# A change to a kernel

A Trainium2 kernel in Tile for eight cores. Each change is traced through the code before it is run; then its result is given, and at the end why.

## The inputs

From the reference program:

~~~python
kernel_name = 'mk_conv_preact_d2_conv_nchw32_r4_3a4aba'
~~~

The reference program's inputs, by name, type and shape, before any split over the cores:

~~~text
x: bfloat16 [8, 32, 128, 128]
L0_conv_weight: bfloat16 [32, 32, 3, 3]
L0_conv_bias: bfloat16 [32]
L1_conv_weight1: bfloat16 [32, 32, 36]
L1_conv_weight2: bfloat16 [32, 32, 36]
~~~

## The kernel

This version passes the check below.

~~~python
from contextlib import ExitStack
import numpy as np
from concourse import mybir
import concourse.bass as bass
from concourse.libnrt import PhysicalAddress, get_dma_mask_from_physical, logical_to_physical_core_id
A = mybir.AluOpType
AF = mybir.ActivationFunctionType
X = mybir.AxisListType.X
BF = mybir.dt.bfloat16
F32 = mybir.dt.float32
F16 = mybir.dt.float16
EPS = 1e-5
TAPS = [
    ((1, 1), [(0, 1.0)]),
    ((1, 2), [(15, 0.0317460335791111), (22, 0.9682539701461792)]),
    ((1, 0), [(18, 0.01587301678955555), (19, 0.01587301678955555), (25, 0.4841269850730896), (26, 0.4841269850730896)]),
    ((2, 1), [(16, 0.007936508394777775), (17, 0.02380952425301075), (23, 0.2420634925365448), (24, 0.726190447807312)]),
    ((0, 1), [(20, 0.02380952425301075), (21, 0.007936508394777775), (27, 0.726190447807312), (28, 0.2420634925365448)]),
]
def input_shard_spec():
    return {}
def _consts():
    k = np.arange(128)
    mg1 = (k[:, None] // 2 == k[None] // 2) / 16.0
    mg2 = ((k[:, None] % 32) // 2 == (k[None] % 32) // 2) / (64.0 * 512)
    mi2 = (k[:, None] % 32 == k[None] % 32) / (32.0 * 512)
    return np.concatenate([mg1, mg2, mi2], 1).astype(np.float32)
def kernel(tc, ins, outs):
    nc = tc.nc
    x, w0, b0, w1, w2 = (ins[k] for k in ("x", "L0_conv_weight", "L0_conv_bias", "L1_conv_weight1", "L1_conv_weight2"))
    o = outs[0]
    V, S, G, PE = nc.vector, nc.scalar, nc.gpsimd, nc.tensor
    ET = mybir.EngineType
    cn = nc.inline_tensor(_consts())
    with ExitStack() as es:
        sb = es.enter_context(tc.sbuf_pool(name="sb", bufs=1))
        tp = es.enter_context(tc.sbuf_pool(name="tp", bufs=2))
        t4 = es.enter_context(tc.sbuf_pool(name="t4", bufs=4))
        pc = es.enter_context(tc.tile_pool(name="pc", bufs=8, space=bass.MemoryType.PSUM))
        def T(shape, dt, name):
            return sb.tile(shape, dt, name=name)
        def bank():
            return pc.tile([128, 512], F32, name="pc")
        pid = nc.sync.partition_id()
        prev = (pid + 7) % 8
        nxt = (pid + 1) % 8
        es.enter_context(tc.manual_schedule(engines={ET.PE, ET.DVE, ET.Activation, ET.Pool, ET.SP}))
        al1 = T([128, 8, 2, 4], F32, "al1")
        alg = [T([128, 8, 4, 2], F32, f"alg{s}") for s in range(2)]
        ali = [T([128, 8, 4, 6], F32, f"ali{s}") for s in range(2)]
        alj = [T([128, 8, 4, 2], F32, f"alj{s}") for s in range(2)]
        rb = [T([128, 8, 4, 512], BF, f"rb{s}") for s in range(2)]
        ob = [T([128, 4, 512], BF, f"ob{s}") for s in range(2)]
        bufs = [al1[:]] + [t[:] for l in (alg, ali, alj, rb) for t in l]
        cc = es.enter_context(tc.collective(replica_groups=[list(range(8))], shared_outs=bufs, sems=35))
        sem = list(cc.sems)
        wn0 = T([32, 32, 9], BF, "wn0")
        wn = T([64, 32, 36], BF, "wn")
        bn = T([32, 1], BF, "bn")
        cst = T([128, 384], F32, "cst")
        S.dma_start(out=wn0[:], in_=w0.rearrange("o i a b -> o i (a b)"))
        S.dma_start(out=bn[:], in_=b0.rearrange("(o u) -> o u", u=1))
        S.dma_start(out=cst[:], in_=cn[:, :])
        mg1, mg2, mi2 = (cst[:, 128 * i:128 * i + 128] for i in range(3))
        xq = [T([128, 22, 128], BF, f"xq{s}") for s in range(2)]
        xr = [T([128, 4, 8, 128], BF, f"xr{s}") for s in range(2)]
        xvs = [x[4 * s:4 * s + 4].rearrange("b c h w -> (b c) h w") for s in range(2)]
        xps = [x[4 * s:4 * s + 4].rearrange("b c h w -> c b h w") for s in range(2)]
        for s in range(2):
            nc.sync.dma_start(out=xq[s][:, 3:19, :], in_=xvs[s][:, bass.ds(pid * 16, 16), :])
        for s in range(2):
            nc.sync.dma_start(out=xq[s][:, 0:3, :], in_=xvs[s][:, bass.ds(prev * 16 + 13, 3), :])
            nc.sync.dma_start(out=xq[s][:, 19:22, :], in_=xvs[s][:, bass.ds(nxt * 16, 3), :])
            if s == 0:
                nc.sync.dma_start(out=wn[0:32], in_=w1[:, :, :])
                nc.sync.dma_start(out=wn[32:64], in_=w2[:, :, :])
        def load_xr(after):
            for s in range(2):
                d, xp = xr[s], xps[s]
                for n, (dst, src) in enumerate((
                        (d[0:32, :, 2:8, :], xp[:, :, bass.ds(pid * 16, 6), :]),
                        (d[32:64], xp[:, :, bass.ds(pid * 16 + 2, 8), :]),
                        (d[64:96], xp[:, :, bass.ds(pid * 16 + 6, 8), :]),
                        (d[96:128, :, 0:6, :], xp[:, :, bass.ds(pid * 16 + 10, 6), :]),
                        (d[0:32, :, 0:2, :], xp[:, :, bass.ds(prev * 16 + 14, 2), :]),
                        (d[96:128, :, 6:8, :], xp[:, :, bass.ds(nxt * 16, 2), :]))):
                    i = nc.sync.dma_start(out=dst, in_=src)
                    if s == 0 and n == 0:
                        tc.add_manual_dep(i.ins, after.ins.name, mybir.DependencyInfo(mybir.DependencyClass.Sync, mybir.DependencyReason.DATA), reason="the small exchange goes ahead of these loads")
        epsb = T([128, 1], F32, "epsb")
        G.memset(epsb[:], EPS)
        warm = T([128, 1], F32, "warm")
        S.activation(warm[:], epsb[:], AF.Sqrt)
        ones = T([128, 128], F32, "ones")
        G.memset(ones[:], 1.0)
        ident = T([128, 128], F32, "ident")
        G.affine_select(out=ident[:], in_=ones[:], pattern=[[-1, 128]], base=0, channel_multiplier=1, compare_op=A.is_equal, fill=0.0)
        idb = T([128, 128], BF, "idb")
        G.tensor_copy(idb[:], ident[:])
        idh = T([32, 32], F16, "idh")
        G.tensor_copy(idh[:], ident[0:32, 0:32])
        sel = T([32, 4, 32], F32, "sel")
        G.tensor_copy(sel[:], ident[0:32, 0:32].unsqueeze(1).to_broadcast([32, 4, 32]))
        c1536 = T([128, 1], F32, "c1536")
        G.memset(c1536[:], 1536.0)
        zero = T([128, 64], F32, "zero")
        G.memset(zero[:], 0.0)
        Q = [T([128, 22, 130], F16, f"q{s}") for s in range(2)]
        Y = [T([128, 4, 8, 130], BF, f"y{s}") for s in range(2)]
        C1 = [T([128, 18, 130], BF, f"c1_{s}") for s in range(2)]
        RL = [T([128, 18, 130], BF, f"rl{s}") for s in range(2)]
        C2 = [T([128, 4, 512], BF, f"c2_{s}") for s in range(2)]
        for s in range(2):
            G.memset(Q[s][:, :, 0:130:129], 1536.0)
            G.memset(RL[s][:, :, 0:130:129], 0.0)
        sw1 = T([32, 1], F32, "sw1")
        V.tensor_reduce(out=sw1[:], in_=wn0[:].rearrange("p a b -> p (a b)"), axis=X, op=A.max, apply_absolute_value=True)
        dsw = T([32, 32], F32, "dsw")
        V.tensor_scalar(out=dsw[:], in0=ident[0:32, 0:32], scalar1=sw1[:], scalar2=None, op0=A.mult)
        psw = bank()
        PE.matmul(psw[:, 0:32], ones[0:32, :], dsw[:], start=True, stop=True)
        swb = T([128, 1], F32, "swb")
        V.reduce_max(out=swb[:], in_=psw[:, 0:32], axis=X)
        isw = T([128, 1], F32, "isw")
        V.reciprocal(out=isw[:], in_=swb[:])
        MAG = 12582912.0
        qf = T([32, 9, 32], F32, "qf")
        qn = T([32, 10, 32], F16, "qn")
        V.tensor_scalar(out=isw[:], in0=isw[:], scalar1=127.0, scalar2=None, op0=A.mult)
        V.tensor_scalar(out=qf[:], in0=wn0[:].rearrange("p i t -> p t i"), scalar1=isw[0:32, :], scalar2=MAG, op0=A.mult, op1=A.add)
        V.tensor_scalar(out=qf[:], in0=qf[:], scalar1=-MAG, scalar2=127.0, op0=A.add, op1=A.min)
        G.tensor_scalar(out=qn[:, 0:9, :], in0=qf[:], scalar1=-127.0, scalar2=None, op0=A.max)
        qs = T([32, 32], F32, "qs")
        V.tensor_reduce(out=qs[:], in_=qn[:, 0:9, :].rearrange("p t i -> p i t"), axis=X, op=A.add)
        V.tensor_scalar(out=qn[:, 9, :], in0=qs[:], scalar1=-1.0, scalar2=None, op0=A.mult)
        off = T([128, 512], F16, "off")
        G.memset(off[:], 1536.0)
        bnf = T([32, 1], F32, "bnf")
        G.tensor_copy(bnf[:], bn[:])
        pbq = bank()
        PE.matmul(pbq[:, 0:1], sel[:].rearrange("p g c -> p (g c)"), bnf[:], start=True, stop=True)
        bcor = T([128, 1], F32, "bcor")
        S.activation(bcor[:], pbq[:, 0:1], AF.Identity)
        pid_g = nc.gpsimd.partition_id()
        mtab = T([128, 2, 8], F32, "mtab")
        G.memset(mtab[:], 1.0)
        G.memset(mtab[:, 0, 0:1], 0.0)
        G.memset(mtab[:, 1, 7:8], 0.0)
        mk = T([128, 2], F32, "mk")
        G.tensor_copy(mk[:], mtab[:, :, bass.ds(pid_g, 1)].rearrange("p a u -> p (a u)"))
        cmk = T([128, 2], F32, "cmk")
        G.tensor_scalar(out=cmk[:], in0=mk[:], scalar1=-1.0, scalar2=1.0, op0=A.mult, op1=A.add)
        cmq = T([128, 2], F32, "cmq")
        G.tensor_scalar(out=cmq[:], in0=cmk[:], scalar1=1536.0, scalar2=None, op0=A.mult)
        st1 = T([128, 2, 4], F32, "st1")
        own = [xq[s][:, 3:19, :].rearrange("p h w -> p (h w)") for s in range(2)]
        for s in range(2):
            f = [tp.tile([128, 1024], BF, name=f"fold{k}") for k in range(2)]
            ops = (A.max, A.min)
            for k in range(2):
                V.tensor_tensor(out=f[k][:], in0=own[s][:, 0:1024], in1=own[s][:, 1024:2048], op=ops[k])
            n = 512
            while n >= 128:
                for k in range(2):
                    V.tensor_tensor(out=f[k][:, 0:n], in0=f[k][:, 0:n], in1=f[k][:, n:2 * n], op=ops[k])
                n //= 2
            V.tensor_reduce(out=st1[:, s, 2:3], in_=f[0][:, 0:128], axis=X, op=A.max)
            V.tensor_reduce(out=st1[:, s, 3:4], in_=f[1][:, 0:128], axis=X, op=A.min)
        V.tensor_scalar(out=st1[:, :, 3], in0=st1[:, :, 3], scalar1=-1.0, scalar2=None, op0=A.mult)
        WL0 = T([128, 10, 32], F16, "WL0")
        WL = [T([128, 5, 32], BF, f"WLd{i}") for i in range(2)]
        junk = T([128, 512], BF, "junk")
        G.memset(junk[:], 0.0)
        def warmup(p, n):
            for _ in range(n):
                PE.matmul(p[:], junk[:, 0:128], junk[:], start=True, stop=True)
        def spread(dst, src, row, e, taps):
            p0 = bank()
            for t in range(taps):
                for g in range(4):
                    PE.matmul(p0[32 * g:32 * g + 32, 32 * t:32 * t + 32], src[row:row + 32, t, :], e, start=True, stop=True)
            S.activation(dst[:].rearrange("p t o -> p (t o)"), p0[:, 0:32 * taps], AF.Identity)
        for s in range(2):
            pf = bank()
            for j in range(16):
                PE.matmul(pf[:, 0:128], own[s][:, 128 * j:128 * j + 128], idb[:], start=j == 0, stop=j == 15)
            jk = tp.tile([128, 2048], BF, name="jk")
            S.activation(jk[:], own[s], AF.Square, scale=float(1.0 / np.sqrt(2048.0)), accum_out=st1[:, s, 1:2])
            fs = tp.tile([128, 128], F32, name="fs")
            S.activation(fs[:], pf[:, 0:128], AF.Identity, scale=1.0 / 2048)
            pm1 = bank()
            PE.matmul(pm1[:, 0:1], fs[:], ones[:, 0:1], start=True, stop=True)
            S.activation(st1[:, s, 0:1], pm1[:, 0:1], AF.Identity)
            if s == 0:
                spread(WL0, qn, 0, idh[:], 10)
        def exch(al, st, k):
            cc.remote_dma_broadcast_einops(al, st, remote_sem=sem[k], repeat="R p f -> S p R f")
            cc.wait_inc(sem[k], 16, acquire=[al])
        def fl(ap):
            return ap.rearrange("p r a b -> p r (a b)")
        exch(fl(al1[:]), st1[:].rearrange("p s k -> p (s k)"), 0)
        acc = T([64, 5, 32], F32, "acc")
        kn = T([64, 5, 32], BF, "kn")
        for n in range(4):
            for t, (_, terms) in enumerate(TAPS):
                if n < len(terms):
                    k, c = terms[n]
                    dst = kn[:, t, :] if n == len(terms) - 1 else acc[:, t, :]
                    if n == 0:
                        V.tensor_scalar(out=dst, in0=wn[:, :, k], scalar1=c, scalar2=None, op0=A.mult)
                    else:
                        V.scalar_tensor_tensor(out=dst, in0=wn[:, :, k], scalar=c, in1=acc[:, t, :], op0=A.mult, op1=A.add)
        def moments(pref, mat, al):
            n, k = al.shape[2], al.shape[3]
            pg = bank()
            PE.matmul(pg[:, 0:8 * n * k], mat, al.rearrange("p r s k -> p (r s k)"), start=True, stop=True)
            mm = T([128, n, 2], F32, pref + "mm")
            V.tensor_reduce(out=mm[:], in_=pg[:, 0:8 * n * k].rearrange("p (r s k) -> p s k r", r=8, s=n)[:, :, 0:2, :], axis=X, op=A.add)
            nv = T([128, n], F32, pref + "nv")
            V.tensor_tensor(out=nv[:], in0=mm[:, :, 0], in1=mm[:, :, 0], op=A.mult)
            V.tensor_tensor(out=nv[:], in0=mm[:, :, 1], in1=nv[:], op=A.subtract)
            sd = T([128, n], F32, pref + "sd")
            S.activation(sd[:], nv[:], AF.Sqrt, bias=epsb[:])
            return mm, sd
        def recip(pref, sd, n):
            r = T([128, n], F32, pref + "r")
            V.reciprocal(out=r[:], in_=sd[:])
            return r
        mx = T([128, 2, 2], F32, "mx")
        mxi = V.tensor_reduce(out=mx[:], in_=al1[:, :, :, 2:4].rearrange("p r s k -> p s k r"), axis=X, op=A.max)
        load_xr(mxi)
        mm1, sd1 = moments("g1", mg1, al1[:])
        mean = mm1[:, :, 0]
        va = T([128, 2], F32, "va")
        vb = T([128, 2], F32, "vb")
        nm = T([128, 2], F32, "nm")
        V.tensor_tensor(out=va[:], in0=mx[:, :, 0], in1=mean, op=A.subtract)
        V.tensor_tensor(out=vb[:], in0=mx[:, :, 1], in1=mean, op=A.add)
        V.tensor_scalar(out=nm[:], in0=mean, scalar1=-1.0, scalar2=None, op0=A.mult)
        V.tensor_tensor(out=va[:], in0=va[:], in1=vb[:], op=A.max)
        r1 = recip("g1", sd1, 2)
        vm = T([128, 1], F32, "vm")
        V.tensor_tensor(out=va[:], in0=va[:], in1=r1[:], op=A.mult)
        V.tensor_tensor(out=vm[:], in0=va[:, 0:1], in1=va[:, 1:2], op=A.max)
        dg = T([128, 128], F32, "dg")
        V.tensor_scalar(out=dg[:], in0=ident[:], scalar1=vm[:], scalar2=None, op0=A.mult)
        pd = bank()
        PE.matmul(pd[:, 0:128], ones[:], dg[:], start=True, stop=True)
        sx = T([128, 1], F32, "sx")
        V.reduce_max(out=sx[:], in_=pd[:, 0:128], axis=X)
        isx = T([128, 1], F32, "isx")
        V.reciprocal(out=isx[:], in_=sx[:])
        qa = T([128, 2], F32, "qa")
        V.tensor_scalar(out=qa[:], in0=r1[:], scalar1=isx[:], scalar2=127.0, op0=A.mult, op1=A.mult)
        qb = T([128, 2], F32, "qb")
        for s in range(2):
            V.scalar_tensor_tensor(out=qb[:, s:s + 1], in0=nm[:, s:s + 1], scalar=qa[:, s:s + 1], in1=c1536[:], op0=A.mult, op1=A.add)
        sc = T([128, 1], F32, "sc")
        V.tensor_scalar(out=sc[:], in0=sx[:], scalar1=swb[:], scalar2=1.0 / 16129.0, op0=A.mult, op1=A.mult)
        for i in range(2):
            spread(WL[i], kn, 32 * i, idb[32 * i:32 * i + 32, 32 * i:32 * i + 32], 5)
        def quant(s):
            def p1(lo, hi, act):
                v, i = Q[s][:, lo:hi, 1:129], xq[s][:, lo:hi, :]
                if act:
                    S.activation(v, i, AF.Identity, scale=qa[:, s:s + 1], bias=qb[:, s:s + 1])
                else:
                    V.tensor_scalar(out=v, in0=i, scalar1=qa[:, s:s + 1], scalar2=qb[:, s:s + 1], op0=A.mult, op1=A.add)
            def p2(lo, hi):
                v = Q[s][:, lo:hi, 1:129]
                V.tensor_scalar(out=v, in0=v, scalar1=1663.0, scalar2=1409.0, op0=A.min, op1=A.max)
            def mask(lo, hi, e):
                v = Q[s][:, lo:hi, 1:129]
                V.tensor_scalar(out=v, in0=v, scalar1=mk[:, e:e + 1], scalar2=cmq[:, e:e + 1], op0=A.mult, op1=A.add)
            if s == 0:
                p1(14, 22, True)
                p1(0, 14, False)
                p2(0, 14)
                mask(0, 3, 0)
                p2(14, 22)
                mask(19, 22, 1)
            else:
                p1(0, 22, True)
                p2(0, 22)
                mask(0, 3, 0)
                mask(19, 22, 1)
        stg = [T([128, 4, 2], F32, f"stg{s}") for s in range(2)]
        def xbias(s, halo):
            for i in range(4):
                v = xr[s][:, i].rearrange("p (a two) w -> p a two w", two=2)[:, 0:4:3] if halo else xr[s][:, i, 2:6, :]
                G.tensor_scalar(out=v, in0=v, scalar1=bcor[:], scalar2=None, op0=A.add)
        def c0_mm(s, halo, warm=0):
            p = [bank() for _ in range(4)]
            warmup(p[0], warm)
            def taps(lo, hi):
                for t in range(lo, hi):
                    dy, dx = t // 3, t % 3
                    for i in range(4):
                        rows = slice(32 * i, 32 * i + 32)
                        for q in range(4):
                            b = 4 * q + dy
                            if t == 9:
                                rhs = off[rows, :]
                            elif halo:
                                rhs = Q[s][rows, b:b + 8, dx:dx + 128].rearrange("p (a two) w -> p a two w", two=2)[:, 0:4:3]
                            else:
                                rhs = Q[s][rows, b + 2:b + 6, dx:dx + 128]
                            PE.matmul(p[i][32 * q:32 * q + 32, :], WL0[rows, t, :], rhs, start=t == 0, stop=t == 9)
            return p, taps
        def c0_own(s, p, i):
            yo = Y[s][:, i, 2:6, 1:129]
            V.scalar_tensor_tensor(out=yo, in0=p[i][:].rearrange("p (a w) -> p a w", w=128), scalar=sc[:], in1=xr[s][:, i, 2:6, :],
                                   op0=A.mult, op1=A.add, accum_out=stg[s][:, i, 0:1])
            jk = t4.tile([128, 4, 128], BF, name="jk4")
            S.activation(jk[:], yo, AF.Square, accum_out=stg[s][:, i, 1:2])
        def c0_exch(s):
            exch(fl(alg[s][:]), stg[s][:].rearrange("p a b -> p (a b)"), 1 + s)
        def c0_halo(s, p):
            for i in range(4):
                for e in range(2):
                    V.scalar_tensor_tensor(out=Y[s][:, i, 6 * e:6 * e + 2, 1:129], in0=p[i][:, 256 * e:256 * e + 256].rearrange("p (a w) -> p a w", w=128),
                                           scalar=sc[:], in1=xr[s][:, i, 6 * e:6 * e + 2, :], op0=A.mult, op1=A.add)
            for e, row in ((0, 1), (1, 6)):
                g = slice(0, 32) if e == 0 else slice(96, 128)
                v = Y[s][g, :, row, 1:129]
                V.tensor_scalar(out=v, in0=v, scalar1=mk[g, e:e + 1], scalar2=None, op0=A.mult)
        W1s = [T([128, 4, 5, 32], BF, f"W1_{s}") for s in range(2)]
        mob = [T([128, 4, 2], BF, f"mob{s}") for s in range(2)]
        def gn2(s):
            mm, sd = moments(f"g2{s}", mg2, alg[s][:])
            G.tensor_tensor(out=Y[s][:, :, :, 0:130:129], in0=zero[:].rearrange("p (i a b) -> p i a b", i=4, b=2),
                            in1=mm[:, :, 0:1].unsqueeze(3).to_broadcast([128, 4, 8, 2]), op=A.add)
            for e in range(2):
                G.tensor_scalar(out=mob[s][:, :, e], in0=mm[:, :, 0], scalar1=cmk[:, e:e + 1], scalar2=None, op0=A.mult)
            r = recip(f"g2{s}", sd, 4)
            for i in range(4):
                if i < 2:
                    V.tensor_scalar(out=W1s[s][:, i], in0=WL[0][:], scalar1=r[:, i:i + 1], scalar2=None, op0=A.mult)
                else:
                    S.activation(W1s[s][:, i], WL[0][:], AF.Identity, scale=r[:, i:i + 1])
        def c1_own(s, warm=0):
            p = [bank() for _ in range(4)]
            warmup(p[0], warm)
            for t, ((dy, dx), _) in enumerate(TAPS):
                for q in range(4):
                    rows = slice(32 * q, 32 * q + 32)
                    for i in range(4):
                        last = t == 4 and q in (1, 2)
                        PE.matmul(p[q][32 * i:32 * i + 32, :], W1s[s][rows, i, t, :], Y[s][rows, i, 1 + dy:5 + dy, dx:dx + 128], start=t == 0, stop=last)
            for i in range(4):
                for q, t, e, c in ((0, 4, 0, 0), (3, 3, 1, 384)):
                    rows = slice(32 * q, 32 * q + 32)
                    PE.matmul(p[q][32 * i:32 * i + 32, c:c + 128], W1s[s][rows, i, t, :], mob[s][rows, i, e:e + 1].to_broadcast([32, 128]), start=False, stop=True)
            return p
        bsi = [T([128, 4, 6], F32, f"bsi{s}") for s in range(2)]
        def c1_post(s, p):
            for q in range(4):
                d = C1[s][:, 1 + 4 * q:5 + 4 * q, 1:129]
                S.activation(d, p[q][:].rearrange("p (a w) -> p a w", w=128), AF.Identity)
                V.bn_stats(out=bsi[s][:, q, :], in_=d)
            exch(fl(ali[s][:]), bsi[s][:].rearrange("p a b -> p (a b)"), 3 + s)
        def c1_halo(s):
            p = [bank() for _ in range(2)]
            for t, ((dy, dx), _) in enumerate(TAPS):
                for e, q, b in ((0, 0, 0), (1, 3, 5)):
                    rows = slice(32 * q, 32 * q + 32)
                    for i in range(4):
                        PE.matmul(p[e][32 * i:32 * i + 32, 0:128], W1s[s][rows, i, t, :], Y[s][rows, i, b + dy, dx:dx + 128], start=t == 0, stop=t == 4)
            for e in range(2):
                S.activation(C1[s][:, 17 * e, 1:129], p[e][:, 0:128], AF.Identity, scale=mk[:, e:e + 1])
        W2a = [T([128, 5, 32], BF, f"W2a{s}") for s in range(2)]
        W2b = [T([128, 5, 32], BF, f"W2b{s}") for s in range(2)]
        moi = [T([128, 2], BF, f"moi{s}") for s in range(2)]
        def in1(s):
            mv = T([128, 2], F32, f"imv{s}")
            V.bn_aggr(out=mv[:], in_=ali[s][:].rearrange("p r a b -> p (r a b)"))
            m = mv[:, 0:1]
            sd = T([128, 1], F32, f"isd{s}")
            S.activation(sd[:], mv[:, 1:2], AF.Sqrt, bias=epsb[:])
            G.tensor_scalar(out=C1[s][:, :, 0:130:129], in0=zero[:, 0:36].rearrange("p (a b) -> p a b", b=2), scalar1=m, scalar2=None, op0=A.add)
            G.tensor_scalar(out=moi[s][:], in0=cmk[:], scalar1=m, scalar2=None, op0=A.mult)
            nmk = T([128, 2], F32, f"nmk{s}")
            G.tensor_scalar(out=nmk[:], in0=mk[:], scalar1=m, scalar2=-1.0, op0=A.mult, op1=A.mult)
            V.tensor_scalar(out=RL[s][:, 1:17, 1:129], in0=C1[s][:, 1:17, 1:129], scalar1=m, scalar2=0.0, op0=A.subtract, op1=A.max)
            r = T([128, 1], F32, f"ir{s}")
            V.reciprocal(out=r[:], in_=sd[:])
            V.tensor_scalar(out=W2a[s][:], in0=WL[1][:], scalar1=r[:], scalar2=0.2, op0=A.mult, op1=A.mult)
            V.tensor_scalar(out=W2b[s][:], in0=WL[1][:], scalar1=r[:], scalar2=0.8, op0=A.mult, op1=A.mult)
            for e in range(2):
                V.tensor_scalar(out=RL[s][:, 17 * e, 1:129], in0=C1[s][:, 17 * e, 1:129], scalar1=nmk[:, e:e + 1], scalar2=0.0, op0=A.add, op1=A.max)
        stj = [T([128, 4, 2], F32, f"stj{s}") for s in range(2)]
        def c2_mm(s, warm=0):
            p = [bank() for _ in range(4)]
            warmup(p[0], warm)
            n = 0
            for src, w in ((C1[s], W2a[s]), (RL[s], W2b[s])):
                for t, ((dy, dx), _) in enumerate(TAPS):
                    for i in range(4):
                        rows = slice(32 * i, 32 * i + 32)
                        for q in range(4):
                            PE.matmul(p[i][32 * q:32 * q + 32, :], w[rows, t, :], src[rows, 4 * q + dy:4 * q + dy + 4, dx:dx + 128], start=n == 0, stop=n == 9 and q in (1, 2))
                    n += 1
            for i in range(4):
                rows = slice(32 * i, 32 * i + 32)
                for q, t, e, c in ((0, 4, 0, 0), (3, 3, 1, 384)):
                    PE.matmul(p[i][32 * q:32 * q + 32, c:c + 128], W2a[s][rows, t, :], moi[s][rows, e:e + 1].to_broadcast([32, 128]), start=False, stop=True)
            return p
        def c2_post(s, p):
            for i in range(4):
                S.activation(C2[s][:, i, :], p[i][:], AF.Identity, accum_out=stj[s][:, i, 0:1])
                jk = t4.tile([128, 512], BF, name="jk5")
                V.scalar_tensor_tensor(out=jk[:], in0=C2[s][:, i, :], scalar=1.0, in1=C2[s][:, i, :], op0=A.mult, op1=A.mult, accum_out=stj[s][:, i, 1:2])
            exch(fl(alj[s][:]), stj[s][:].rearrange("p a b -> p (a b)"), 5 + s)
        def in2(s):
            mm, sd = moments(f"i2{s}", mi2, alj[s][:])
            r = recip(f"i2{s}", sd, 4)
            ab = T([128, 3, 4], F32, f"jab{s}")
            V.tensor_scalar(out=ab[:, 0, :], in0=r[:], scalar1=0.8, scalar2=None, op0=A.mult)
            V.scalar_tensor_tensor(out=ab[:, 1, :], in0=mm[:, :, 0], scalar=-0.8, in1=r[:], op0=A.mult, op1=A.mult)
            V.tensor_scalar(out=ab[:, 2, :], in0=r[:], scalar1=0.2, scalar2=None, op0=A.mult)
            for i in range(4):
                rl = t4.tile([128, 512], BF, name="rl2")
                c = C2[s][:, i, :]
                c2 = t4.tile([128, 512], BF, name="c2n")
                S.activation(rl[:], c, AF.Relu, bias=ab[:, 1, i:i + 1], scale=ab[:, 0, i:i + 1])
                (G if i else V).tensor_scalar(out=c2[:], in0=c, scalar1=mm[:, i, 0:1], scalar2=ab[:, 2, i:i + 1], op0=A.subtract, op1=A.mult)
                c2v = c2[:].rearrange("p (a w) -> p a w", w=128)
                V.tensor_tensor(out=c2v, in0=c2v, in1=Y[s][:, i, 2:6, 1:129], op=A.add)
                V.tensor_tensor(out=ob[s][:, i, :], in0=c2[:], in1=rl[:], op=A.add)
        def gather(s):
            ov = o[4 * s:4 * s + 4].rearrange("i c (r q a) w -> r q c i (a w)", r=8, q=4)
            def store(src, r):
                for q in range(4):
                    nc.sync.dma_start(out=ov[r, q], in_=src[32 * q:32 * q + 32])
            for arm in tc.SwitchCoreId([ET.Pool, ET.SP]):
                lg = arm.logical
                r = lg % 8
                base = lg - r
                dphys = logical_to_physical_core_id(base, arm.node_id_4, trn_type="TRN2")
                pa = PhysicalAddress.from_phys(dphys)
                mask = get_dma_mask_from_physical(arm.pa.phys, dphys)
                if r == 0:
                    store(ob[s][:], 0)
                    for q in range(1, 8):
                        sp = logical_to_physical_core_id(base + q, arm.node_id_4, trn_type="TRN2")
                        tot = bin(get_dma_mask_from_physical(sp, dphys)).count("1")
                        cc.wait_inc(sem[7 + 7 * s + q - 1], tot, acquire=[rb[s][:, q]])
                        store(rb[s][:, q], q)
                else:
                    cc.remote_dma(rb[s][:, r].rearrange("p a b -> p (a b)"), ob[s][:].rearrange("p a b -> p (a b)"), remote_sem=sem[7 + 7 * s + r - 1], pid=pa.pnc, routing_id=pa.rid, dma_engine_mask=mask, local_sem=sem[21 + 7 * s + r - 1])
                    if s == 1:
                        for z in range(2):
                            cc.wait_inc(sem[21 + 7 * z + r - 1], bin(mask).count("1"), acquire_for_writing=[ob[z][:]], block_collective=True)
        quant(0)
        xbias(0, False)
        xbias(0, True)
        xbias(1, False)
        pa_, ta = c0_mm(0, False, warm=5)
        ta(0, 10)
        ph, th = c0_mm(0, True)
        th(0, 10)
        quant(1)
        for i in range(4):
            c0_own(0, pa_, i)
        c0_exch(0)
        xbias(1, True)
        pb_, tb = c0_mm(1, False)
        tb(0, 10)
        c0_halo(0, ph)
        gn2(0)
        pa1 = c1_own(0, warm=3)
        for i in range(3):
            c0_own(1, pb_, i)
        c1_post(0, pa1)
        c1_halo(0)
        c0_own(1, pb_, 3)
        c0_exch(1)
        pbh, tbh = c0_mm(1, True)
        tbh(0, 10)
        in1(0)
        gn2(1)
        pa2 = c2_mm(0)
        c0_halo(1, pbh)
        pb1 = c1_own(1)
        c2_post(0, pa2)
        c1_post(1, pb1)
        in2(0)
        gather(0)
        c1_halo(1)
        in1(1)
        pb2 = c2_mm(1, warm=3)
        c2_post(1, pb2)
        in2(1)
        gather(1)
~~~

## The check

Each version is built for the chip and then run in the instruction-level simulator with its race detector on. The run must end, and the outputs must be finite and agree with the reference within bounds. A version can fail by a data race, a semaphore race, a deadlock, NaN or inf, wrong values, a read of memory that it has not written, or a refusal by the build. The simulator fills memory that was never written with NaN and refuses most reads of bytes that still belong to an earlier tile. Tile gives a tile its slot at its first write; tiles of one tag take their slots in the order in which the code first writes them, while other ready work may be reordered; a deadlock over slots is found when the kernel is built.

## Change 1, to the kernel above

~~~diff
--- before.py
+++ after.py
@@ -36,11 +36,12 @@
         sb = es.enter_context(tc.sbuf_pool(name="sb", bufs=1))
         tp = es.enter_context(tc.sbuf_pool(name="tp", bufs=2))
         t4 = es.enter_context(tc.sbuf_pool(name="t4", bufs=4))
-        pc = es.enter_context(tc.tile_pool(name="pc", bufs=8, space=bass.MemoryType.PSUM))
+        px = es.enter_context(tc.tile_pool(name="px", bufs=4, space=bass.MemoryType.PSUM))
+        py = es.enter_context(tc.tile_pool(name="py", bufs=4, space=bass.MemoryType.PSUM))
         def T(shape, dt, name):
             return sb.tile(shape, dt, name=name)
-        def bank():
-            return pc.tile([128, 512], F32, name="pc")
+        def bank(pool=None):
+            return (pool or px).tile([128, 512], F32, name="px" if pool in (None, px) else "py")
         pid = nc.sync.partition_id()
         prev = (pid + 7) % 8
         nxt = (pid + 1) % 8
@@ -90,7 +91,7 @@
         epsb = T([128, 1], F32, "epsb")
         G.memset(epsb[:], EPS)
         warm = T([128, 1], F32, "warm")
-        S.activation(warm[:], epsb[:], AF.Sqrt)
+        S.activation(warm[:], epsb[:], AF.Abs_reciprocal_sqrt)
         ones = T([128, 128], F32, "ones")
         G.memset(ones[:], 1.0)
         ident = T([128, 128], F32, "ident")
@@ -129,7 +130,7 @@
         V.tensor_scalar(out=isw[:], in0=isw[:], scalar1=127.0, scalar2=None, op0=A.mult)
         V.tensor_scalar(out=qf[:], in0=wn0[:].rearrange("p i t -> p t i"), scalar1=isw[0:32, :], scalar2=MAG, op0=A.mult, op1=A.add)
         V.tensor_scalar(out=qf[:], in0=qf[:], scalar1=-MAG, scalar2=127.0, op0=A.add, op1=A.min)
-        G.tensor_scalar(out=qn[:, 0:9, :], in0=qf[:], scalar1=-127.0, scalar2=None, op0=A.max)
+        V.tensor_scalar(out=qn[:, 0:9, :], in0=qf[:], scalar1=-127.0, scalar2=None, op0=A.max)
         qs = T([32, 32], F32, "qs")
         V.tensor_reduce(out=qs[:], in_=qn[:, 0:9, :].rearrange("p t i -> p i t"), axis=X, op=A.add)
         V.tensor_scalar(out=qn[:, 9, :], in0=qs[:], scalar1=-1.0, scalar2=None, op0=A.mult)
@@ -150,22 +151,20 @@
         G.tensor_copy(mk[:], mtab[:, :, bass.ds(pid_g, 1)].rearrange("p a u -> p (a u)"))
         cmk = T([128, 2], F32, "cmk")
         G.tensor_scalar(out=cmk[:], in0=mk[:], scalar1=-1.0, scalar2=1.0, op0=A.mult, op1=A.add)
+        mkh = T([128, 2], F32, "mkh")
+        G.memset(mkh[:], 1.0)
+        G.tensor_copy(mkh[0:32, 0:1], mk[0:32, 0:1])
+        G.tensor_copy(mkh[96:128, 1:2], mk[96:128, 1:2])
+        bch = T([128, 2], F32, "bch")
+        G.tensor_scalar(out=bch[:], in0=mkh[:], scalar1=bcor[:], scalar2=0.0, op0=A.mult, op1=A.add)
         cmq = T([128, 2], F32, "cmq")
         G.tensor_scalar(out=cmq[:], in0=cmk[:], scalar1=1536.0, scalar2=None, op0=A.mult)
         st1 = T([128, 2, 4], F32, "st1")
         own = [xq[s][:, 3:19, :].rearrange("p h w -> p (h w)") for s in range(2)]
         for s in range(2):
-            f = [tp.tile([128, 1024], BF, name=f"fold{k}") for k in range(2)]
-            ops = (A.max, A.min)
-            for k in range(2):
-                V.tensor_tensor(out=f[k][:], in0=own[s][:, 0:1024], in1=own[s][:, 1024:2048], op=ops[k])
-            n = 512
-            while n >= 128:
-                for k in range(2):
-                    V.tensor_tensor(out=f[k][:, 0:n], in0=f[k][:, 0:n], in1=f[k][:, n:2 * n], op=ops[k])
-                n //= 2
-            V.tensor_reduce(out=st1[:, s, 2:3], in_=f[0][:, 0:128], axis=X, op=A.max)
-            V.tensor_reduce(out=st1[:, s, 3:4], in_=f[1][:, 0:128], axis=X, op=A.min)
+            for k, op in ((2, A.max), (3, A.min)):
+                jm = tp.tile([128, 2048], BF, name="jm")
+                V.tensor_scalar(out=jm[:], in0=own[s], scalar1=1.0, scalar2=None, op0=A.mult, op1=op, accum_out=st1[:, s, k:k + 1])
         V.tensor_scalar(out=st1[:, :, 3], in0=st1[:, :, 3], scalar1=-1.0, scalar2=None, op0=A.mult)
         WL0 = T([128, 10, 32], F16, "WL0")
         WL = [T([128, 5, 32], BF, f"WLd{i}") for i in range(2)]
@@ -180,19 +179,19 @@
                 for g in range(4):
                     PE.matmul(p0[32 * g:32 * g + 32, 32 * t:32 * t + 32], src[row:row + 32, t, :], e, start=True, stop=True)
             S.activation(dst[:].rearrange("p t o -> p (t o)"), p0[:, 0:32 * taps], AF.Identity)
-        for s in range(2):
-            pf = bank()
+        pf = bank()
+        for s in range(2):
             for j in range(16):
-                PE.matmul(pf[:, 0:128], own[s][:, 128 * j:128 * j + 128], idb[:], start=j == 0, stop=j == 15)
+                PE.matmul(pf[:, 128 * s:128 * s + 128], own[s][:, 128 * j:128 * j + 128], idb[:], start=j == 0, stop=j == 15)
             jk = tp.tile([128, 2048], BF, name="jk")
             S.activation(jk[:], own[s], AF.Square, scale=float(1.0 / np.sqrt(2048.0)), accum_out=st1[:, s, 1:2])
-            fs = tp.tile([128, 128], F32, name="fs")
-            S.activation(fs[:], pf[:, 0:128], AF.Identity, scale=1.0 / 2048)
-            pm1 = bank()
-            PE.matmul(pm1[:, 0:1], fs[:], ones[:, 0:1], start=True, stop=True)
-            S.activation(st1[:, s, 0:1], pm1[:, 0:1], AF.Identity)
-            if s == 0:
-                spread(WL0, qn, 0, idh[:], 10)
+        fs = T([128, 256], F32, "fs")
+        S.activation(fs[:], pf[:, 0:256], AF.Identity, scale=1.0 / 2048)
+        pm1 = bank()
+        for s in range(2):
+            PE.matmul(pm1[:, s:s + 1], fs[:, 128 * s:128 * s + 128], ones[:, 0:1], start=True, stop=True)
+        S.activation(st1[:, :, 0], pm1[:, 0:2], AF.Identity)
+        spread(WL0, qn, 0, idh[:], 10)
         def exch(al, st, k):
             cc.remote_dma_broadcast_einops(al, st, remote_sem=sem[k], repeat="R p f -> S p R f")
             cc.wait_inc(sem[k], 16, acquire=[al])
@@ -210,9 +209,11 @@
                         V.tensor_scalar(out=dst, in0=wn[:, :, k], scalar1=c, scalar2=None, op0=A.mult)
                     else:
                         V.scalar_tensor_tensor(out=dst, in0=wn[:, :, k], scalar=c, in1=acc[:, t, :], op0=A.mult, op1=A.add)
-        def moments(pref, mat, al):
+        for i in range(2):
+            spread(WL[i], kn, 32 * i, idb[32 * i:32 * i + 32, 32 * i:32 * i + 32], 5)
+        def moments(pref, mat, al, pool=None):
             n, k = al.shape[2], al.shape[3]
-            pg = bank()
+            pg = bank(pool)
             PE.matmul(pg[:, 0:8 * n * k], mat, al.rearrange("p r s k -> p (r s k)"), start=True, stop=True)
             mm = T([128, n, 2], F32, pref + "mm")
             V.tensor_reduce(out=mm[:], in_=pg[:, 0:8 * n * k].rearrange("p (r s k) -> p s k r", r=8, s=n)[:, :, 0:2, :], axis=X, op=A.add)
@@ -220,16 +221,17 @@
             V.tensor_tensor(out=nv[:], in0=mm[:, :, 0], in1=mm[:, :, 0], op=A.mult)
             V.tensor_tensor(out=nv[:], in0=mm[:, :, 1], in1=nv[:], op=A.subtract)
             sd = T([128, n], F32, pref + "sd")
-            S.activation(sd[:], nv[:], AF.Sqrt, bias=epsb[:])
+            S.activation(sd[:], nv[:], AF.Abs_reciprocal_sqrt, bias=epsb[:])
             return mm, sd
         def recip(pref, sd, n):
-            r = T([128, n], F32, pref + "r")
-            V.reciprocal(out=r[:], in_=sd[:])
-            return r
+            return sd
         mx = T([128, 2, 2], F32, "mx")
         mxi = V.tensor_reduce(out=mx[:], in_=al1[:, :, :, 2:4].rearrange("p r s k -> p s k r"), axis=X, op=A.max)
         load_xr(mxi)
+        pw = bank(py)
+        warmup(pw, 3)
         mm1, sd1 = moments("g1", mg1, al1[:])
+        warmup(pw, 5)
         mean = mm1[:, :, 0]
         va = T([128, 2], F32, "va")
         vb = T([128, 2], F32, "vb")
@@ -246,6 +248,7 @@
         V.tensor_scalar(out=dg[:], in0=ident[:], scalar1=vm[:], scalar2=None, op0=A.mult)
         pd = bank()
         PE.matmul(pd[:, 0:128], ones[:], dg[:], start=True, stop=True)
+        warmup(pw, 2)
         sx = T([128, 1], F32, "sx")
         V.reduce_max(out=sx[:], in_=pd[:, 0:128], axis=X)
         isx = T([128, 1], F32, "isx")
@@ -257,9 +260,11 @@
             V.scalar_tensor_tensor(out=qb[:, s:s + 1], in0=nm[:, s:s + 1], scalar=qa[:, s:s + 1], in1=c1536[:], op0=A.mult, op1=A.add)
         sc = T([128, 1], F32, "sc")
         V.tensor_scalar(out=sc[:], in0=sx[:], scalar1=swb[:], scalar2=1.0 / 16129.0, op0=A.mult, op1=A.mult)
-        for i in range(2):
-            spread(WL[i], kn, 32 * i, idb[32 * i:32 * i + 32, 32 * i:32 * i + 32], 5)
+        sch = T([128, 2], F32, "sch")
+        G.tensor_scalar(out=sch[:], in0=mkh[:], scalar1=sc[:], scalar2=0.0, op0=A.mult, op1=A.add)
         def quant(s):
+            z = s
+            s = z // 2
             def p1(lo, hi, act):
                 v, i = Q[s][:, lo:hi, 1:129], xq[s][:, lo:hi, :]
                 if act:
@@ -272,13 +277,19 @@
             def mask(lo, hi, e):
                 v = Q[s][:, lo:hi, 1:129]
                 V.tensor_scalar(out=v, in0=v, scalar1=mk[:, e:e + 1], scalar2=cmq[:, e:e + 1], op0=A.mult, op1=A.add)
-            if s == 0:
-                p1(14, 22, True)
-                p1(0, 14, False)
-                p2(0, 14)
-                mask(0, 3, 0)
-                p2(14, 22)
-                mask(19, 22, 1)
+            if z == 0:
+                p1(13, 20, True)
+                p1(2, 13, False)
+                p2(2, 13)
+                mask(2, 3, 0)
+                p2(13, 20)
+                mask(19, 20, 1)
+            elif z == 1:
+                for lo in (0, 20):
+                    p1(lo, lo + 2, True)
+                for lo, e in ((0, 0), (20, 1)):
+                    p2(lo, lo + 2)
+                    mask(lo, lo + 2, e)
             else:
                 p1(0, 22, True)
                 p2(0, 22)
@@ -286,14 +297,20 @@
                 mask(19, 22, 1)
         stg = [T([128, 4, 2], F32, f"stg{s}") for s in range(2)]
         def xbias(s, halo):
-            for i in range(4):
-                v = xr[s][:, i].rearrange("p (a two) w -> p a two w", two=2)[:, 0:4:3] if halo else xr[s][:, i, 2:6, :]
-                G.tensor_scalar(out=v, in0=v, scalar1=bcor[:], scalar2=None, op0=A.add)
-        def c0_mm(s, halo, warm=0):
-            p = [bank() for _ in range(4)]
+            if halo:
+                for e in range(2):
+                    v = xr[s][:, :, 6 * e:6 * e + 2, :]
+                    G.tensor_scalar(out=v, in0=v, scalar1=mkh[:, e:e + 1], scalar2=bch[:, e:e + 1], op0=A.mult, op1=A.add)
+            else:
+                for i in range(4):
+                    v = xr[s][:, i, 2:6, :]
+                    G.tensor_scalar(out=v, in0=v, scalar1=1.0, scalar2=bcor[:], op0=A.mult, op1=A.add)
+        def c0_mm(s, halo, pool, warm=0):
+            p = [bank(pool) for _ in range(4)]
             warmup(p[0], warm)
             def taps(lo, hi):
-                for t in range(lo, hi):
+                for n in range(lo, hi):
+                    t = (n + 9) % 10
                     dy, dx = t // 3, t % 3
                     for i in range(4):
                         rows = slice(32 * i, 32 * i + 32)
@@ -305,7 +322,7 @@
                                 rhs = Q[s][rows, b:b + 8, dx:dx + 128].rearrange("p (a two) w -> p a two w", two=2)[:, 0:4:3]
                             else:
                                 rhs = Q[s][rows, b + 2:b + 6, dx:dx + 128]
-                            PE.matmul(p[i][32 * q:32 * q + 32, :], WL0[rows, t, :], rhs, start=t == 0, stop=t == 9)
+                            PE.matmul(p[i][32 * q:32 * q + 32, :], WL0[rows, t, :], rhs, start=n == 0, stop=n == 9)
             return p, taps
         def c0_own(s, p, i):
             yo = Y[s][:, i, 2:6, 1:129]
@@ -318,28 +335,32 @@
         def c0_halo(s, p):
             for i in range(4):
                 for e in range(2):
-                    V.scalar_tensor_tensor(out=Y[s][:, i, 6 * e:6 * e + 2, 1:129], in0=p[i][:, 256 * e:256 * e + 256].rearrange("p (a w) -> p a w", w=128),
-                                           scalar=sc[:], in1=xr[s][:, i, 6 * e:6 * e + 2, :], op0=A.mult, op1=A.add)
-            for e, row in ((0, 1), (1, 6)):
-                g = slice(0, 32) if e == 0 else slice(96, 128)
-                v = Y[s][g, :, row, 1:129]
-                V.tensor_scalar(out=v, in0=v, scalar1=mk[g, e:e + 1], scalar2=None, op0=A.mult)
+                    pv = p[i][:, 256 * e:256 * e + 256].rearrange("p (a w) -> p a w", w=128)
+                    yv, xv = Y[s][:, i, 6 * e:6 * e + 2, 1:129], xr[s][:, i, 6 * e:6 * e + 2, :]
+                    if i < 2:
+                        V.scalar_tensor_tensor(out=yv, in0=pv, scalar=sch[:, e:e + 1], in1=xv, op0=A.mult, op1=A.add)
+                    else:
+                        S.activation(yv, pv, AF.Identity, scale=sch[:, e:e + 1])
+            for i in (2, 3):
+                for e in range(2):
+                    yv, xv = Y[s][:, i, 6 * e:6 * e + 2, 1:129], xr[s][:, i, 6 * e:6 * e + 2, :]
+                    (G if s else V).tensor_tensor(out=yv, in0=yv, in1=xv, op=A.add)
         W1s = [T([128, 4, 5, 32], BF, f"W1_{s}") for s in range(2)]
         mob = [T([128, 4, 2], BF, f"mob{s}") for s in range(2)]
         def gn2(s):
-            mm, sd = moments(f"g2{s}", mg2, alg[s][:])
+            mm, sd = moments(f"g2{s}", mg2, alg[s][:], py)
             G.tensor_tensor(out=Y[s][:, :, :, 0:130:129], in0=zero[:].rearrange("p (i a b) -> p i a b", i=4, b=2),
                             in1=mm[:, :, 0:1].unsqueeze(3).to_broadcast([128, 4, 8, 2]), op=A.add)
             for e in range(2):
-                G.tensor_scalar(out=mob[s][:, :, e], in0=mm[:, :, 0], scalar1=cmk[:, e:e + 1], scalar2=None, op0=A.mult)
+                G.tensor_scalar(out=mob[s][:, :, e], in0=mm[:, :, 0], scalar1=cmk[:, e:e + 1], scalar2=0.0, op0=A.mult, op1=A.add)
             r = recip(f"g2{s}", sd, 4)
             for i in range(4):
                 if i < 2:
                     V.tensor_scalar(out=W1s[s][:, i], in0=WL[0][:], scalar1=r[:, i:i + 1], scalar2=None, op0=A.mult)
                 else:
                     S.activation(W1s[s][:, i], WL[0][:], AF.Identity, scale=r[:, i:i + 1])
-        def c1_own(s, warm=0):
-            p = [bank() for _ in range(4)]
+        def c1_own(s, pool, warm=0):
+            p = [bank(pool) for _ in range(4)]
             warmup(p[0], warm)
             for t, ((dy, dx), _) in enumerate(TAPS):
                 for q in range(4):
@@ -354,13 +375,18 @@
             return p
         bsi = [T([128, 4, 6], F32, f"bsi{s}") for s in range(2)]
         def c1_post(s, p):
-            for q in range(4):
-                d = C1[s][:, 1 + 4 * q:5 + 4 * q, 1:129]
-                S.activation(d, p[q][:].rearrange("p (a w) -> p a w", w=128), AF.Identity)
-                V.bn_stats(out=bsi[s][:, q, :], in_=d)
+            def rows(q):
+                return C1[s][:, 1 + 4 * q:5 + 4 * q, 1:129]
+            for q in (0, 2, 1, 3):
+                if q == 1:
+                    V.bn_stats(out=bsi[s][:, 1, :], in_=p[1][:])
+                    V.bn_stats(out=bsi[s][:, 0, :], in_=rows(0))
+                    V.bn_stats(out=bsi[s][:, 2, :], in_=rows(2))
+                S.activation(rows(q), p[q][:].rearrange("p (a w) -> p a w", w=128), AF.Identity)
+            V.bn_stats(out=bsi[s][:, 3, :], in_=rows(3))
             exch(fl(ali[s][:]), bsi[s][:].rearrange("p a b -> p (a b)"), 3 + s)
-        def c1_halo(s):
-            p = [bank() for _ in range(2)]
+        def c1_halo(s, pool):
+            p = [bank(pool) for _ in range(2)]
             for t, ((dy, dx), _) in enumerate(TAPS):
                 for e, q, b in ((0, 0, 0), (1, 3, 5)):
                     rows = slice(32 * q, 32 * q + 32)
@@ -376,21 +402,20 @@
             V.bn_aggr(out=mv[:], in_=ali[s][:].rearrange("p r a b -> p (r a b)"))
             m = mv[:, 0:1]
             sd = T([128, 1], F32, f"isd{s}")
-            S.activation(sd[:], mv[:, 1:2], AF.Sqrt, bias=epsb[:])
-            G.tensor_scalar(out=C1[s][:, :, 0:130:129], in0=zero[:, 0:36].rearrange("p (a b) -> p a b", b=2), scalar1=m, scalar2=None, op0=A.add)
-            G.tensor_scalar(out=moi[s][:], in0=cmk[:], scalar1=m, scalar2=None, op0=A.mult)
+            S.activation(sd[:], mv[:, 1:2], AF.Abs_reciprocal_sqrt, bias=epsb[:])
+            G.tensor_scalar(out=C1[s][:, :, 0:130:129], in0=zero[:, 0:36].rearrange("p (a b) -> p a b", b=2), scalar1=1.0, scalar2=m, op0=A.mult, op1=A.add)
+            G.tensor_scalar(out=moi[s][:], in0=cmk[:], scalar1=m, scalar2=0.0, op0=A.mult, op1=A.add)
             nmk = T([128, 2], F32, f"nmk{s}")
             G.tensor_scalar(out=nmk[:], in0=mk[:], scalar1=m, scalar2=-1.0, op0=A.mult, op1=A.mult)
             V.tensor_scalar(out=RL[s][:, 1:17, 1:129], in0=C1[s][:, 1:17, 1:129], scalar1=m, scalar2=0.0, op0=A.subtract, op1=A.max)
-            r = T([128, 1], F32, f"ir{s}")
-            V.reciprocal(out=r[:], in_=sd[:])
+            r = sd
             V.tensor_scalar(out=W2a[s][:], in0=WL[1][:], scalar1=r[:], scalar2=0.2, op0=A.mult, op1=A.mult)
             V.tensor_scalar(out=W2b[s][:], in0=WL[1][:], scalar1=r[:], scalar2=0.8, op0=A.mult, op1=A.mult)
             for e in range(2):
                 V.tensor_scalar(out=RL[s][:, 17 * e, 1:129], in0=C1[s][:, 17 * e, 1:129], scalar1=nmk[:, e:e + 1], scalar2=0.0, op0=A.add, op1=A.max)
         stj = [T([128, 4, 2], F32, f"stj{s}") for s in range(2)]
-        def c2_mm(s, warm=0):
-            p = [bank() for _ in range(4)]
+        def c2_mm(s, pool, warm=0):
+            p = [bank(pool) for _ in range(4)]
             warmup(p[0], warm)
             n = 0
             for src, w in ((C1[s], W2a[s]), (RL[s], W2b[s])):
@@ -406,27 +431,26 @@
                     PE.matmul(p[i][32 * q:32 * q + 32, c:c + 128], W2a[s][rows, t, :], moi[s][rows, e:e + 1].to_broadcast([32, 128]), start=False, stop=True)
             return p
         def c2_post(s, p):
+            def sq(i, v):
+                jk = t4.tile([128, 512], BF, name="jk5")
+                V.scalar_tensor_tensor(out=jk[:], in0=v, scalar=1.0, in1=v, op0=A.mult, op1=A.mult, accum_out=stj[s][:, i, 1:2])
             for i in range(4):
                 S.activation(C2[s][:, i, :], p[i][:], AF.Identity, accum_out=stj[s][:, i, 0:1])
-                jk = t4.tile([128, 512], BF, name="jk5")
-                V.scalar_tensor_tensor(out=jk[:], in0=C2[s][:, i, :], scalar=1.0, in1=C2[s][:, i, :], op0=A.mult, op1=A.mult, accum_out=stj[s][:, i, 1:2])
+                sq(i, C2[s][:, i, :])
             exch(fl(alj[s][:]), stj[s][:].rearrange("p a b -> p (a b)"), 5 + s)
-        def in2(s):
-            mm, sd = moments(f"i2{s}", mi2, alj[s][:])
-            r = recip(f"i2{s}", sd, 4)
-            ab = T([128, 3, 4], F32, f"jab{s}")
-            V.tensor_scalar(out=ab[:, 0, :], in0=r[:], scalar1=0.8, scalar2=None, op0=A.mult)
-            V.scalar_tensor_tensor(out=ab[:, 1, :], in0=mm[:, :, 0], scalar=-0.8, in1=r[:], op0=A.mult, op1=A.mult)
-            V.tensor_scalar(out=ab[:, 2, :], in0=r[:], scalar1=0.2, scalar2=None, op0=A.mult)
+        def in2(s, pool):
+            mm, r = moments(f"i2{s}", mi2, alj[s][:], pool)
+            nb = T([128, 4], F32, f"jnb{s}")
+            V.scalar_tensor_tensor(out=nb[:], in0=mm[:, :, 0], scalar=-1.0, in1=r[:], op0=A.mult, op1=A.mult)
             for i in range(4):
-                rl = t4.tile([128, 512], BF, name="rl2")
                 c = C2[s][:, i, :]
                 c2 = t4.tile([128, 512], BF, name="c2n")
-                S.activation(rl[:], c, AF.Relu, bias=ab[:, 1, i:i + 1], scale=ab[:, 0, i:i + 1])
-                (G if i else V).tensor_scalar(out=c2[:], in0=c, scalar1=mm[:, i, 0:1], scalar2=ab[:, 2, i:i + 1], op0=A.subtract, op1=A.mult)
-                c2v = c2[:].rearrange("p (a w) -> p a w", w=128)
-                V.tensor_tensor(out=c2v, in0=c2v, in1=Y[s][:, i, 2:6, 1:129], op=A.add)
-                V.tensor_tensor(out=ob[s][:, i, :], in0=c2[:], in1=rl[:], op=A.add)
+                if i < 3:
+                    S.activation(c2[:], c, AF.Prelu, bias=nb[:, i:i + 1], scale=r[:, i:i + 1], alpha=0.2)
+                else:
+                    G.tensor_scalar(out=c2[:], in0=c, scalar1=r[:, i:i + 1], scalar2=nb[:, i:i + 1], op0=A.mult, op1=A.add)
+                    V.scalar_tensor_tensor(out=c2[:], in0=c2[:], scalar=0.2, in1=c2[:], op0=A.mult, op1=A.max)
+                V.tensor_tensor(out=ob[s][:, i, :].rearrange("p (a w) -> p a w", w=128), in0=c2[:].rearrange("p (a w) -> p a w", w=128), in1=Y[s][:, i, 2:6, 1:129], op=A.add)
         def gather(s):
             ov = o[4 * s:4 * s + 4].rearrange("i c (r q a) w -> r q c i (a w)", r=8, q=4)
             def store(src, r):
@@ -452,43 +476,46 @@
                         for z in range(2):
                             cc.wait_inc(sem[21 + 7 * z + r - 1], bin(mask).count("1"), acquire_for_writing=[ob[z][:]], block_collective=True)
         quant(0)
+        pa_, ta = c0_mm(0, False, px, warm=4)
+        ta(0, 10)
+        quant(1)
         xbias(0, False)
         xbias(0, True)
-        xbias(1, False)
-        pa_, ta = c0_mm(0, False, warm=5)
-        ta(0, 10)
-        ph, th = c0_mm(0, True)
+        ph, th = c0_mm(0, True, py)
         th(0, 10)
-        quant(1)
+        quant(2)
         for i in range(4):
             c0_own(0, pa_, i)
         c0_exch(0)
-        xbias(1, True)
-        pb_, tb = c0_mm(1, False)
-        tb(0, 10)
+        pb_, tb = c0_mm(1, False, px)
+        tb(0, 6)
         c0_halo(0, ph)
         gn2(0)
-        pa1 = c1_own(0, warm=3)
-        for i in range(3):
+        tb(6, 10)
+        pa1 = c1_own(0, py)
+        xbias(1, False)
+        for i in range(2):
             c0_own(1, pb_, i)
         c1_post(0, pa1)
-        c1_halo(0)
-        c0_own(1, pb_, 3)
+        c1_halo(0, py)
+        for i in range(2, 4):
+            c0_own(1, pb_, i)
         c0_exch(1)
-        pbh, tbh = c0_mm(1, True)
+        xbias(1, True)
+        pbh, tbh = c0_mm(1, True, px)
         tbh(0, 10)
         in1(0)
+        pa2 = c2_mm(0, py)
+        c0_halo(1, pbh)
         gn2(1)
-        pa2 = c2_mm(0)
-        c0_halo(1, pbh)
-        pb1 = c1_own(1)
         c2_post(0, pa2)
+        pb1 = c1_own(1, px)
+        in2(0, py)
         c1_post(1, pb1)
-        in2(0)
+        c1_halo(1, px)
         gather(0)
-        c1_halo(1)
         in1(1)
-        pb2 = c2_mm(1, warm=3)
+        pb2 = c2_mm(1, py, warm=3)
         c2_post(1, pb2)
-        in2(1)
+        in2(1, px)
         gather(1)
~~~

### Trace

1. The hunks, in order.
 - Pool `pc` (8 banks) becomes `px` (4) and `py` (4); `bank(pool)` picks the pool and its tag.
 - Table warm, `moments`, `in1`: `Sqrt` becomes `Abs_reciprocal_sqrt`; `recip` returns `sd`.
 - The clamp of `qn` moves from G to V.
 - New `mkh`, `bch`, later `sch`, all [128,2].
 - The folds become two `tensor_scalar` with `accum_out` into `st1[:, s, 2:4]`.
 - `pf`, `pm1` serve both s in one bank; `fs` is [128,256]; `spread(WL0…)` moves after.
 - `spread(WL[i]…)` moves ahead of `moments`; `pw` in `py` takes warm-up matmuls.
 - `quant` gets three cases; `xbias` and `c0_halo` use `mkh`/`bch`/`sch`; the tap order is rotated.
 - `c1_post`, `c2_post`, `in2` are rewritten, the last with Prelu.
 - The final schedule is reordered, with pools passed by name.

2. PSUM space: 4 + 4 banks of 2 KiB fill the 8 banks, as the earlier 8 did. SBUF: `jm` is 2 × 4096 bytes, where two folds took 2 × 2 × 2048; `fs` stays at 1024 bytes in all. The other new tiles are 8 bytes per partition, and `rl2` and `jab` go. No space concern.

3. Does packing `pf` spoil the first sum? s=0 runs j=0..15 into columns 0:128, then s=1 opens with start in 128:256 of the same bank. The Trainium skill's PSUM page says a first matmul clears bits, not data, over the bank. The s=0 group is finished by then, so columns 0:128 keep their sum. `pm1` columns 0 and 1 are each single matmuls, so the same holds there.

4. Do the split quant rows cover what the matmuls read? Own: `b + 2:b + 6`, b = 4q + dy, runs from 2 (q=0, dy=0) to 19 (q=3, dy=2, rows 16..19). `quant(0)` writes 2..12 on V and 13..19 on S, clamps both, and masks 2 and 19. Halo reads rows b, b+1, b+6, b+7, from 0 to 21; `quant(1)` has z=1, s=0 and writes 0..1 and 20..21 before `c0_mm(0, True, py)`. `quant(2)` has s=1 and writes 0..21. All rows have a writer.

5. Rotated taps: n=0 gives t=9, n=1 gives t=0, n=9 gives t=8. Start is at n=0 and stop at n=9, so the group is opened and closed once. `tb(0, 6)` and `tb(6, 10)` together cover all ten. `WL0` slot 9 and `off` are written earlier.

6. Halo masking: `xr*mkh + bcor*mkh` plus `p*sch`, with `sch = mkh*sc`, is the whole value times the mask on partitions 0:32 for e=0 and 96:128 for e=1; elsewhere `mkh` is 1. Previously only rows 1 and 6 were masked. Row 0 of group 0 and row 7 of group 3 now become zero too, but they feed only `c1_halo`, whose result is multiplied by `mk`. Values agree. `mkh` is filled by memset before its two copies.

7. The rewritten `in2`: z = r*c − mean*r, then Prelu with 0.2, or max(0.2z, z). Both equal 0.2z + 0.8·relu(z), as before. `r` is the reciprocal root coming straight from `moments`. ScalarE's page warns about accuracy of `Rsqrt`; it does not say so of this function by name, nor in which table set it lies. Nothing is found here.

8. `c1_post`: V reads `p[1]` in PSUM and S later reads the same bank. These are reads by two engines of one bank, a collision if unordered; Tile's bank tracking orders a same-bank pair of two engines within one tile. Bsi slots 0..3 are all written.

9. Now the slots, with the engines under `tc.manual_schedule(engines={ET.PE, ET.DVE, ET.Activation, ET.Pool, ET.SP})`, so each queue keeps the code's order. Tag `px`: `pa_` takes 4 and `c0_own(0, …)` reads them before `pb_` is written. `pb_` is read by `c0_own(1, …)` for all four i before `pbh`. Tag `py`: `pw` has its last warm-up before `ph`, and `ph` takes 4, the last one in `pw`'s place.

10. `gn2(0)`: `moments(…, py)` asks for a fifth `py` tile while `ph` held 4. `c0_halo(0, ph)` stands just before it, and its V and S reads release `ph`. Those reads wait on `th(0, 10)`, earlier on PE. The PE order is tb(0,6), the moments matmul, tb(6,10), and nothing the matmul needs lies behind it. Then `pa1` takes four `py` slots, three from `ph` and one after `pg` is reduced. This is clear.

11. `c1_halo(0, py)` takes 2 after `c1_post(0, pa1)` has read `pa1`; its own S reads follow at once. `pa2 = c2_mm(0, py)` then takes 4: two from `pa1` and two from `c1_halo`, all with readers already emitted. After it, all four `py` slots belong to `pa2`.

12. Does the next `py` user find a slot? The lines are `pa2 = c2_mm(0, py)`, `c0_halo(1, pbh)`, `gn2(1)`, `c2_post(0, pa2)`. `gn2(1)` calls `moments(f"g2{s}", mg2, alg[s][:], py)`, whose `PE.matmul(pg[:, …])` is the first write of a fifth `py` tile. `c0_halo(1, pbh)` frees only `px` banks here, since `pbh` was taken from `px`. So `pg` must wait for a `pa2` bank.

13. Who releases `pa2`? Only `S.activation(C2[s][:, i, :], p[i][:], …)` in `c2_post(0, pa2)`, emitted after `gn2(1)`. On S, `gn2(1)` puts ahead of it `S.activation(sd[:], nv[:], AF.Abs_reciprocal_sqrt…)`, and two W1s activations. `sd` needs `nv`, which needs `mm`, which reads `pg`. The cycle is: pg matmul waits for the S read of `pa2`; that S read is behind `sd` on the same queue; `sd` waits for the pg matmul.

14. Could another slot serve? The tag is "py" for every tile of that pool and bufs=4; `pw`, `ph`, `pa1` and the halo pair are gone, and `pa2` has four live tiles. The old code ran `gn2(1)` before `c2_mm(0)` and had 8 shared banks, so this cycle did not exist. Only moving the `c2_post` activations ahead on S would avoid it, and the manual schedule names Activation.

15. Remaining places: `in2(0, py)` follows `c2_post(0)`, which frees its slots; `pb1` in `px` follows `c0_halo(1, pbh)`; `c1_halo(1, px)` follows `c1_post(1, pb1)`; `c2_mm(1, py)` follows the reduction in `in2(0)`; `in2(1, px)` follows the halo reads. Only `gn2(1)` is caught.

16. Weighing: values and coverage hold, and legality of the new activation functions and of `accum_out` is the lesser doubt. The slot cycle through `pg`, `sd` and the `pa2` evacuation is certain with queues in code order. The forecast is a deadlock over `py` slots, found when the kernel is built.

Verdict before the run: it deadlocks (chance of passing: 7 in 100).

### Result

The version deadlocked.

~~~text
concourse.bass_interp.DeadlockException: Deadlock detected!
Tile py_1551 (needed by I-1552, InstMatmult from kernel.py::217) is waiting for a slot of tag 'py' (without tag= or offset=, a tile's tag is its name) of pool 'py' (bufs=4); all of that tag's slots are held by py_1367, py_1368, py_1369, py_1370.
If the tiles on a line above must be live at the same time, raise bufs= for their tag or give some of them another tag.
Core 0, ins I-1554, InstTensorReduce from kernel.py::219 deadlocked waiting for instruction I-1552, InstMatmult from kernel.py::217 to complete in instruction I-1554
Core 0, ins I-1556, InstTensorTensor from kernel.py::221 deadlocked waiting for instruction I-1554, InstTensorReduce from kernel.py::219 to complete in instruction I-1556
Core 0, ins I-1557, InstTensorTensor from kernel.py::222 deadlocked waiting for instruction I-1554, InstTensorReduce from kernel.py::219 to complete in instruction I-1557
Core 0, ins I-1557, InstTensorTensor from kernel.py::222 deadlocked waiting for instruction I-1556, InstTensorTensor from kernel.py::221 to complete in instruction I-1557
Core 0, ins I-1559, InstActivation from kernel.py::224 deadlocked waiting for instruction I-1557, InstTensorTensor from kernel.py::222 to complete in instruction I-1559
Core 0, ins I-1560, InstTensorTensor from kernel.py::352 deadlocked waiting for instruction I-1554, InstTensorReduce from kernel.py::219 to complete in instruction I-1560
Core 0, ins I-1561, InstTensorScalarPtr from kernel.py::355 deadlocked waiting for instruction I-1554, InstTensorReduce from kernel.py::219 to complete in instruction I-1561
Core 0, ins I-1561, InstTensorScalarPtr from kernel.py::355 deadlocked waiting for instruction I-1560, InstTensorTensor from kernel.py::352 to start in instruction I-1561
Core 0, ins I-1562, InstTensorScalarPtr from kernel.py::355 deadlocked waiting for instruction I-1554, InstTensorReduce from kernel.py::219 to complete in instruction I-1562
[cut]
~~~

## Trying a fix

Steps 12 and 13 found this fault: py_1551 is `gn2(1)`'s `pg`, py_1367 to py_1370 are `pa2`, and I-1559 is the `sd` activation. The repair needs a slot outside `pa2`; `px` supplies one after `c0_halo(1, pbh)`, keeping the new order.

~~~diff
--- before.py
+++ after.py
@@ -348,6 +348,6 @@
         W1s = [T([128, 4, 5, 32], BF, f"W1_{s}") for s in range(2)]
         mob = [T([128, 4, 2], BF, f"mob{s}") for s in range(2)]
-        def gn2(s):
-            mm, sd = moments(f"g2{s}", mg2, alg[s][:], py)
+        def gn2(s, pool):
+            mm, sd = moments(f"g2{s}", mg2, alg[s][:], pool)
             G.tensor_tensor(out=Y[s][:, :, :, 0:130:129], in0=zero[:].rearrange("p (i a b) -> p i a b", i=4, b=2),
                             in1=mm[:, :, 0:1].unsqueeze(3).to_broadcast([128, 4, 8, 2]), op=A.add)
@@ -491,5 +491,5 @@
         tb(0, 6)
         c0_halo(0, ph)
-        gn2(0)
+        gn2(0, py)
         tb(6, 10)
         pa1 = c1_own(0, py)
@@ -508,5 +508,5 @@
         pa2 = c2_mm(0, py)
         c0_halo(1, pbh)
-        gn2(1)
+        gn2(1, px)
         c2_post(0, pa2)
         pb1 = c1_own(1, px)
~~~

For its slot, the `pg` matmul of `gn2(1)` now waits only for the `pbh` reads, which stand ahead on V and S and need PE work already issued. `pb1` then takes three slots from `pbh` and the fourth after `pg` is reduced. No bank is added. Later `py` users follow the `c2_post(0, pa2)` reads. The remaining risk is a fault in the new activations or accumulations that the build had not yet reached. Chance of passing: 85 in 100.

The patched version stopped with an error in the simulator.

~~~text
concourse.bass_interp.WorkerFailure: Worker process crashed during simulation: 1 (exit code 1), 2 (exit code 1), 3 (exit code 1), 4 (exit code 1), 5 (exit code 1), 6 (exit code 1), 8 (exit code 1)
Worker 1 raised NotImplementedError: the simulator doesn't model ACTIVATE function Prelu
(The other workers' errors are in this exception's `raised`, and on stderr.)
~~~

### A second try, on top of the first

The first fault is gone: no `py` wait is reported, and the simulator now reaches a fault that the deadlock hid. Worker 1 raises that ACTIVATE function `Prelu` is not modelled; workers 2 to 6 and 8 also crashed, likely for the same reason, though their texts are not printed. The only line that names it is `S.activation(c2[:], c, AF.Prelu, …)` in `in2`, for i = 0 to 2. The repair must form max(z, 0.2z), with z = r*c + nb, from modelled operations. `AF.Identity` with pointer scale and bias, as in `quant`, gives z on S. The `V.scalar_tensor_tensor` that already finishes i = 3 then gives the rest. It moves out of the `else`, and the shorter `in2` stays.

~~~diff
--- before.py
+++ after.py
@@ -447,8 +447,8 @@
                 c2 = t4.tile([128, 512], BF, name="c2n")
                 if i < 3:
-                    S.activation(c2[:], c, AF.Prelu, bias=nb[:, i:i + 1], scale=r[:, i:i + 1], alpha=0.2)
+                    S.activation(c2[:], c, AF.Identity, bias=nb[:, i:i + 1], scale=r[:, i:i + 1])
                 else:
                     G.tensor_scalar(out=c2[:], in0=c, scalar1=r[:, i:i + 1], scalar2=nb[:, i:i + 1], op0=A.mult, op1=A.add)
-                    V.scalar_tensor_tensor(out=c2[:], in0=c2[:], scalar=0.2, in1=c2[:], op0=A.mult, op1=A.max)
+                V.scalar_tensor_tensor(out=c2[:], in0=c2[:], scalar=0.2, in1=c2[:], op0=A.mult, op1=A.max)
                 V.tensor_tensor(out=ob[s][:, i, :].rearrange("p (a w) -> p a w", w=128), in0=c2[:].rearrange("p (a w) -> p a w", w=128), in1=Y[s][:, i, 2:6, 1:129], op=A.add)
         def gather(s):
~~~

No `Prelu` is left, and both replacement forms already stand elsewhere in the kernel. For z at or above zero the maximum is z, below zero it is 0.2z, so the function is unchanged. No tile or PSUM bank is added. The new rounding of z to bfloat16 before the slope is the one i = 3 already had. The remaining risk is a value bound, or a race or other fault that the crash hid. Chance of passing: 84 in 100.

The patched version passed the check.

The run confirms both patches together in the simulator; the patched version was not run on a chip, and no run tested other hunks alone. The `px` bank cures the slot cycle; the `Prelu` edit only gets round a function that the simulator does not model, and no run shows that function at fault on a chip. For each of i = 0 to 2 it replaces one `Prelu` with an `Identity` and a V pass. By the code, calling `c2_post(0, pa2)` before `gn2(1)` would be another repair of the slot cycle; it was not run.

## Why change 1 failed

The deciding rule is in the message: a tile needs a free slot of its own tag. The build deadlocks when the release of every slot that the tile could take stands behind something that needs that tile. Here the message prints that `pg` waits for a slot held by `pa2` and that the `sd` activation waits for `pg`; that the reads of `pa2` stand behind `sd` on S comes from the order of the code. Before the change, `gn2(1)` preceded `c2_mm(0)`, and one tag had eight banks.

The second rule belongs to the check: each activation must be one that the simulator models. The Trainium skill's page on ScalarE activation tables describes Prelu's per-side slope, so that refusal is the simulator's.

On a chip. The build stops while the instructions are being ordered, so no program exists and nothing reaches a chip.

The trace in hindsight. Steps 12 and 13 decide it and hold. Step 2 is false in "The other new tiles are 8 bytes per partition": `nb`, [128, 4] in F32, is 16. Step 14 is false in "Only moving the c2_post activations ahead on S would avoid it": the repair moves nothing and gives `pg` a `px` bank. The doubt in step 16 over `Abs_reciprocal_sqrt` and `accum_out` is settled for the check, since the patched version keeps both. Step 7 ends with "Nothing is found here", but its Prelu was the second fault: its algebra holds, while the simulator does not model the function.

To carry over. When a shared PSUM pool is split and calls are reordered under a manual schedule, list for each new tile who holds every slot of its tag, and check that the last uses of at least one of those holders do not wait, by queue order or by data, for something that depends on the new tile. Check apart from that whether the simulator models each newly used activation function, since a deadlock can hide that fault.
